# A change to a kernel

A Trainium2 kernel in raw Bass. Each change is traced through the code before it is run; then its result is given, and at the end why.

## The inputs

From the reference program:

~~~python
kernel_name = 'mk_seq_preln_d1_jaxref_r8_c1e600'
_drawn_inputs = setup_inputs
def setup_inputs(seed: int=0):
    np.random.seed(seed)
    _w = jnp.asarray
    def _L0_attn_setup():
        import jax, jax.numpy as jnp
        import numpy as np
        import math
        N_HEADS = 16
        def _rope_tables(seq_len, head_dim):
            pos = jnp.arange(seq_len, dtype=jnp.float32)
            freqs = jnp.exp(jnp.arange(0, head_dim, 2, dtype=jnp.float32) * (-math.log(10000.0) / head_dim))
            angles = pos[:, None] * freqs[None, :]
            cos_emb = jnp.zeros((seq_len, head_dim), jnp.float32).at[:, 0::2].set(jnp.cos(angles))
            sin_emb = jnp.zeros((seq_len, head_dim), jnp.float32).at[:, 1::2].set(jnp.sin(angles))
            return (cos_emb, sin_emb)
        key = jax.random.key(seed)
        ks = jax.random.split(key, 5)
        B, S, D = (2, 256, 128)
        scale = 1.0 / math.sqrt(D)
        return {'x': jax.random.normal(ks[0], (B, S, D), jnp.float32), 'Wq': jax.random.normal(ks[1], (D, D), jnp.float32) * scale, 'Wk': jax.random.normal(ks[2], (D, D), jnp.float32) * scale, 'Wv': jax.random.normal(ks[3], (D, D), jnp.float32) * scale, 'Wo': jax.random.normal(ks[4], (D, D), jnp.float32) * scale}
    _L0_attn_in = _L0_attn_setup()
    def _L0_ffn_setup():
        import jax, jax.numpy as jnp
        import numpy as np
        B, S, H, F, E = (4, 256, 128, 512, 8)
        key = jax.random.key(seed)
        ks = jax.random.split(key, 8)
        s = 1.0 / np.sqrt(H)
        sf = 1.0 / np.sqrt(F)
        return {'x': jax.random.normal(ks[0], (B, S, H), jnp.float32), 'wr': jax.random.uniform(ks[1], (H, E), jnp.float32, -s, s), 'br': jax.random.uniform(ks[2], (E,), jnp.float32, -s, s), 'w1': jax.random.uniform(ks[3], (E, H, F), jnp.float32, -s, s), 'b1': jax.random.uniform(ks[4], (E, F), jnp.float32, -s, s), 'w2': jax.random.uniform(ks[5], (E, F, H), jnp.float32, -sf, sf), 'b2': jax.random.uniform(ks[6], (E, H), jnp.float32, -sf, sf)}
    _L0_ffn_in = _L0_ffn_setup()
    _d = {'L0_attn_x': _L0_attn_in['x'], 'L0_attn_Wq': _L0_attn_in['Wq'], 'L0_attn_Wk': _L0_attn_in['Wk'], 'L0_attn_Wv': _L0_attn_in['Wv'], 'L0_attn_Wo': _L0_attn_in['Wo'], 'L0_ffn_wr': _L0_ffn_in['wr'], 'L0_ffn_br': _L0_ffn_in['br'], 'L0_ffn_w1': _L0_ffn_in['w1'], 'L0_ffn_b1': _L0_ffn_in['b1'], 'L0_ffn_w2': _L0_ffn_in['w2'], 'L0_ffn_b2': _L0_ffn_in['b2']}
    _x0 = _d['L0_attn_x']
    _d['L0_attn_x'] = jax.random.normal(jax.random.fold_in(jax.random.key(seed), 1), (4, 1024, 128), dtype=_x0.dtype)
    del _x0
    return _d
def setup_inputs(seed=0):
    import zlib
    import numpy as np
    out = dict(_drawn_inputs(seed))
    spreads = {}
    factors = {'L0_ffn_b1': 3.119}
    for name, (base, spread) in spreads.items():
        noise = np.random.default_rng([zlib.crc32(name.encode()), seed]).standard_normal(out[name].shape)
        drawn = base * np.exp(spread * noise) if base else spread * noise
        out[name] = jnp.asarray(drawn.astype(out[name].dtype))
    for name, factor in factors.items():
        out[name] = (out[name] * factor).astype(out[name].dtype)
    return out
~~~

## The kernel

This version passes the check below. Parts that the changes do not touch are left out, as marked.

~~~python
from contextlib import ExitStack
import numpy as np
import concourse.bass as bass
from concourse import mybir
F32 = mybir.dt.float32
F32R = mybir.dt.float32r
U32 = mybir.dt.uint32
I32 = mybir.dt.int32
BF16 = mybir.dt.bfloat16
ALU = mybir.AluOpType
ACT = mybir.ActivationFunctionType
AX_X = mybir.AxisListType.X
B, S, D = 4, 1024, 128
H, HD = 16, 8
E, F = 8, 512
EPS = 1e-5
P = 128
TILES = S // P
FC = F // P
G = 4
NG = H // G
NIT = B * NG
HALF = S // 2
STEPS = 2 * TILES
STACK = 4 * HD
SHIFT = STACK
ROWS = STACK + 2
NTILES = B * TILES
QK_SCALE = 1.0 / float(np.sqrt(HD))
HI_MASK = 0xFFFFF000
SBANKS = 3
LEAD = 7
QUAD = 32
BT = HALF // P
CAP = B * S + P
ROW = 2 * D + 1
NSLOT = B * S // P + E
def s_bank(par, n):
    return (n + par) % SBANKS
def s_last_user(i, par, n):
    if n >= SBANKS:
        return i * (STEPS * G) + (n - SBANKS + 1)
    last = max(m for m in range(STEPS * G) if s_bank(1 - par, m) == s_bank(par, n))
    return (i - 1) * (STEPS * G) + (last + 1)
def attention_ffn(nc, x, wq_t, wk_t, wv_t, wo_t, rope, ident, wr, br, w1, b1, w2, b2, tie, before, spare, plan, out):
    q_parts = nc.dram_tensor("q_parts", (NIT, 2, G * HD, S), F32).ap()
    k_parts = nc.dram_tensor("k_parts", (NIT, 2, G * HD, S), F32).ap()
    v_pad = nc.dram_tensor("v_pad", (NIT, P, TILES * G * QUAD), F32).ap()
    ctx_raw = nc.dram_tensor("ctx_raw", (2 * NIT, P, HALF), F32).ap()
    shift_rows = nc.dram_tensor("shift_rows", (2, QUAD, P), F32).ap()
    sorted_rows = nc.dram_tensor("sorted_rows", (E * CAP + P, ROW), F32).ap()
    with ExitStack() as ctx:
        def sb(name, shape, dt=F32):
            return ctx.enter_context(nc.sbuf_tensor(name, shape, dt))
        x_all = sb("x_all", [P, NTILES, D])
        ident_sb = sb("ident_sb", [P, P])
        row0 = sb("row0", [P, NSLOT], I32)
        expert = sb("expert", [P, NSLOT], I32)
        project_inputs(nc, x, wq_t, wk_t, wv_t, rope, ident, x_all, ident_sb, q_parts, k_parts, v_pad)
        attend(nc, q_parts, k_parts, v_pad, shift_rows, ctx_raw)
        route(nc, x_all, ident_sb, ctx_raw, wo_t, wr, br, tie, before, sorted_rows, spare, plan, row0, expert)
        expert_ffn(nc, ident_sb, sorted_rows, row0, expert, w1, b1, w2, b2, out)
NORM_STEPS = 7
def row_norms(dve, step, count, var_ready, sqrt_done, turn, src, stats, mv, rstd, tmp, gate):
    n = src.shape[1]
    dve.memset(gate, 0.0)
    for c in range(n):
        last = dve.bn_stats(stats[:, c, :], src[:, c, :])
# ... lines 69 to 72 left out
        last = dve.bn_aggr(mv[:, c, :], stats[:, c, :])
# ... lines 74 to 87 left out
def project_inputs(nc, x, wq_t, wk_t, wv_t, rope, ident, x_all, ident_sb, q_parts, k_parts, v_pad):
    with ExitStack() as ctx:
        def sb(name, shape, dt=F32):
            return ctx.enter_context(nc.sbuf_tensor(name, shape, dt))
        def ps(name, shape):
            return ctx.enter_context(nc.psum_tensor(name, shape, F32))
        def sem(name):
            return ctx.enter_context(nc.semaphore(name))
# ... lines 96 to 112 left out
        weights_in = sem("weights_in")
# ... lines 114 to 119 left out
        xt_done = sem("xt_done")
        xt_copied = sem("xt_copied")
# ... lines 122 to 161 left out
        def _(pool):
            nc.gpsimd.memset(v_stage[:], 0.0).then_inc(v_zeroed, 1)
            pool.wait_ge(v_zeroed, 1)
            ones = v_stage[:].rearrange("p g c (j w) -> p (g c j) w", w=QUAD)[:, :, HD:HD + 1]
            nc.gpsimd.memset(ones, 1.0).then_inc(v_zeroed, 1)
            def batch(b):
                for t in range(2):
                    pool.wait_ge(hi_done, 2 * b + t + 1)
                    pool.wait_ge(parts_out, b * (16 * NG * 4))
                    nc.gpsimd.tensor_tensor(qk_lo[:, t, :], qk_rot[:, t, :], qk_hi[:, t, :],
                                            ALU.subtract).then_inc(lo_done, 1)
            batch(0)
            with pool.Fori(1, B) as b:
                batch(b)
# ... lines 176 to 203 left out
        def _(act):
            act.wait_ge(v_zeroed, 2)
            def batch(b):
                act.wait_ge(var_ready, b + 1)
                nc.scalar.activation(norm_tmp[:], mv[:, :, 1], ACT.Sqrt).then_inc(sqrt_done, 1)
                act.wait_ge(xt_done, b + 1)
                act.wait_ge(v_done, b)
                nc.scalar.copy(xn_t[:], tp_ps[:]).then_inc(xt_copied, 1)
                act.wait_ge(v_done, b + 1)
                act.wait_ge(v_out, b * (16 * NG))
                for c in range(TILES):
                    dst = v_stage[:, :, c, :].rearrange("p g (j w) -> p g j w", w=QUAD)[:, :, :, 0:HD]
                    nc.scalar.copy(dst, v_ps[:, c, :].rearrange("p (g j w) -> p g j w", g=NG, w=HD)).then_inc(v_copied, 1)
            batch(0)
            with act.Fori(1, B) as b:
                batch(b)
        @block.tensor
        def _(pe):
            pe.wait_ge(weights_in, 16 * 5)
            def batch(b):
                pe.wait_ge(xn_ready, b + 1)
                pe.wait_ge(xt_copied, b)
                for c in range(TILES):
                    last = nc.tensor.transpose(tp_ps[:, c * P:(c + 1) * P], xn[:, c, :], ident_sb[:])
                last.then_inc(xt_done, 1)
                pe.wait_ge(xt_copied, b + 1)
                pe.wait_ge(rot_done, 2 * b)
                for t, done in enumerate((q_done, k_done)):
                    for h in range(2):
                        last = nc.tensor.matmul(qk_ps[:, t, h * HALF:(h + 1) * HALF], wqk_sb[:, t, :],
                                                xn_t[:, h * HALF:(h + 1) * HALF], start=True, stop=True)
                    last.then_inc(done, 1)
                pe.wait_ge(v_copied, b * TILES)
                for c in range(TILES):
                    last = nc.tensor.matmul(v_ps[:, c, :], xn_t[:, c * P:(c + 1) * P], wv_sb[:], start=True, stop=True)
                last.then_inc(v_done, 1)
            batch(0)
            with pe.Fori(1, B) as b:
                batch(b)
def attend(nc, q_parts, k_parts, v_pad, shift_rows, ctx_raw):
    with ExitStack() as ctx:
        def sb(name, shape, dt=F32):
            return ctx.enter_context(nc.sbuf_tensor(name, shape, dt))
        def ps(name, shape):
            return ctx.enter_context(nc.psum_tensor(name, shape, F32))
        def sem(name):
            return ctx.enter_context(nc.semaphore(name))
# ... lines 251 to 279 left out
        TILES_PER_IT = STEPS * G
        M_HALF = 16
# ... lines 282 to 292 left out
        LOAD = 16 * 16
        VLOAD = 16
        SHIFT_LOAD = 16 * 2
# ... lines 296 to 313 left out
            def iteration(i, par, last=False):
                if not last:
                    sp.wait_ge(m_free, 2 * M_HALF * (i + 1))
                    load_stacks(sp, (i + 2) % NIT, max_q[par], max_k[par], max_in[par])
                    if not (isinstance(i, int) and i == 0):
                        sp.wait_ge(pv_done, STEPS * i)
                    load_stacks(sp, i + 1, exp_q[1 - par], exp_k[1 - par], exp_in[1 - par])
                    sp.dma_start(v_sb[1 - par][:].rearrange("p c j w -> p (c j w)"),
                                 v_pad[bass.ds(i + 1, 1)].rearrange("o p f -> (o p) f")).then_inc(exp_in[1 - par], VLOAD)
                store_shift(sp, i, 1, par)
                sp.wait_ge(ctx_copied, 2 * i + 1)
                sp.dma_start(ctx_raw[bass.ds(2 * i, 1)].rearrange("o p s -> (o p) s"), ctx_sb[0][:]).then_inc(ctx_out[0], 16)
                if not last:
                    store_shift(sp, i + 1, 0, 1 - par)
                sp.wait_ge(ctx_copied, 2 * i + 2)
                sp.dma_start(ctx_raw[bass.ds(2 * i + 1, 1)].rearrange("o p s -> (o p) s"), ctx_sb[1][:]).then_inc(ctx_out[1], 16)
# ... lines 330 to 338 left out
        def _(pool):
            for p in range(2):
                nc.gpsimd.memset(max_q[p][:], 0.0).then_inc(filled, 1)
                nc.gpsimd.memset(max_k[p][:], 0.0).then_inc(filled, 1)
                nc.gpsimd.memset(exp_q[p][:], 0.0).then_inc(filled, 1)
                nc.gpsimd.memset(exp_k[p][:], 0.0).then_inc(filled, 1)
                pool.wait_ge(filled, 8 * p + 4)
                for j in range(G):
                    row = 64 * (j % 2) + SHIFT
                    nc.gpsimd.memset(exp_k[p][row:row + QUAD, j, :], 1.0).then_inc(filled, 1)
                pool.wait_ge(filled, 8 * p + 8)
# ... lines 350 to 383 left out
            def iteration(i, par, first=False):
                for t in range(STEPS):
                    if not (first and t < 2):
                        act.wait_ge(pv_done, STEPS * i + t - 1)
                    for j in range(G):
                        n = G * t + j
                        act.wait_ge(s_ready, TILES_PER_IT * i + n + 1)
                        nc.scalar.activation(probs[t % 2][:, j, :], s_ps[s_bank(par, n)][:], ACT.Exp,
                                             scale=QK_SCALE).then_inc(exp_done, 1)
                    if t == TILES:
                        copy_ctx(i, 0)
                    if t == 0 and not first:
                        copy_ctx(i - 1, 1)
# ... lines 397 to 439 left out
            def iteration(i, par, first=False, last=False):
                for t in range(STEPS):
                    hf = t // TILES
                    probs_v(i, par, t, first)
                    for k in range(G):
                        n = G * t + LEAD + k
                        if not (last and n >= TILES_PER_IT):
                            score_tile(i, par, n)
                        if k < 2 and not last:
                            if t == 0 and k == 0:
                                pe.wait_ge(max_in[1 - par], (i + 2 + par) * (LOAD // 2))
                            max_pair(i + 1, 1 - par, hf, 2 * (t % TILES) + k)
# ... lines 452 to 461 left out
def route(nc, x_all, ident_sb, ctx_raw, wo_t, wr, br, tie, before, sorted_rows, spare, plan, row0_out, expert_out):
    with ExitStack() as ctx:
        def sb(name, shape, dt=F32):
            return ctx.enter_context(nc.sbuf_tensor(name, shape, dt))
        def ps(name, shape):
            return ctx.enter_context(nc.psum_tensor(name, shape, F32))
        def sem(name):
            return ctx.enter_context(nc.semaphore(name))
# ... lines 470 to 475 left out
        spare_sb = sb("spare_sb", [P, ROW])
        caps_sb = sb("caps_sb", [P, E + 2 + NSLOT + NTILES])
# ... lines 478 to 487 left out
        rows = [sb(f"rows{p}", [P, BT, ROW]) for p in range(2)]
# ... lines 489 to 517 left out
        gate_set = sem("gate_set3")
        gated = sem("gated3")
# ... lines 520 to 544 left out
        NB = 2 * B
        N_INPUTS = 16 * 7
        ROUTE_STEPS = 8
        SENT = 16 * BT
        @block.sync
        def _(sp):
            for dst, src in ((wo_sb, wo_t), (wr_sb, wr), (br_sb, br), (tie_sb, tie), (before_f, before),
                             (spare_sb, spare), (caps_sb, plan)):
                sp.dma_start(dst[:], src).then_inc(inputs_in, 16)
            halves = ctx_raw.rearrange("(b g h) p s -> b h p g s", b=B, h=2)
            def load(b, h):
                if not (isinstance(b, int) and b == 0):
                    sp.wait_ge(heads_t, 2 * b + h - 1)
                sp.dma_start(raw[h][:], halves[bass.ds(b, 1), h].rearrange("o p g s -> (o p) g s")).then_inc(raw_in[h], 16)
            for h in range(2):
                load(0, h)
            with sp.Fori(1, B) as b:
                for h in range(2):
                    load(b, h)
        @block.gpsimd
        def _(pool):
            nc.gpsimd.memset(gate_pool[:], 0.0).then_inc(gate_set, 1)
            pool.wait_ge(gate_set, 1)
            def send(b, h):
                k = 2 * b + h
                pool.wait_ge(slot_ready, k + 1)
                pool.wait_ge(gated, k)
                nc.gpsimd.tensor_tensor(gate_pool[:, 1:2], gate_pool[:, 0:1], gate_pool[:, 0:1], ALU.add).then_inc(gated, 1)
                for c in range(BT):
                    nc.gpsimd.indirect_dma_start(sorted_rows, bass.IndirectOffsetOnAxis(ap=slot[h][:, c:c + 1], axis=0),
                                                 rows[h][:, c, :], None).then_inc(sent[h], 16)
            for h in range(2):
                send(0, h)
            with pool.Fori(1, B) as b:
                for h in range(2):
                    send(b, h)
            pool.wait_ge(pads_ready, 1)
            for e in range(E + 1):
                nc.gpsimd.indirect_dma_start(sorted_rows, bass.IndirectOffsetOnAxis(ap=pad[:, e:e + 1], axis=0),
                                             spare_sb[:], None).then_inc(pads_sent, 16)
            for h in range(2):
                pool.wait_ge(sent[h], SENT * B)
            pool.wait_ge(pads_sent, 16 * (E + 1))
        @block.vector
        def _(dve):
# ... lines 590 to 594 left out
            def residual(b, h):
# ... lines 596 to 607 left out
                nc.vector.tensor_tensor(rows[h][:, :, D:2 * D], o_ps[:], x_all[:, bass.ds(2 * BT * b + BT * h, BT), :],
                                        ALU.add).then_inc(res_ready, 1)
                dve.wait_ge(res_ready, k + 1)
                row_norms(nc.vector, norm_step, k * (NORM_STEPS + 1) + 1, var_ready, sqrt_done, k,
                          rows[h][:, :, D:2 * D], stats, mv, rstd[:, :], norm_tmp[:, :], gate[:, :])
                nc.vector.tensor_copy(rows[h][:, :, 2 * D:2 * D + 1], tokens_of(b, h))
# ... lines 614 to 617 left out
            def tokens_of(b, h):
                return tokens[:, bass.ds(2 * BT * b + BT * h, BT)].unsqueeze(2)
            def choose(b, h):
# ... lines 621 to 643 left out
                nc.vector.tensor_copy(taken_bf[:], taken[:]).then_inc(plan_step, 1)
                nc.vector.tensor_reduce(slot_f[:], place[:], AX_X, ALU.add).then_inc(plan_step, 1)
                dve.wait_ge(plan_step, 3 * k + 3)
                if not (isinstance(b, int) and b == 0):
                    dve.wait_ge(sent[h], SENT * b)
                nc.vector.tensor_copy(slot[h][:], slot_f[:]).then_inc(slot_ready, 1)
            tokens = caps_sb_tokens(caps_sb)
# ... lines 651 to 696 left out
        def _(act):
            def first(b, h):
                k = 2 * b + h
                act.wait_ge(mixed_tp, k + 1)
                nc.scalar.copy(mixed_t[:], a_ps[:]).then_inc(mixed_copied, 1)
                act.wait_ge(var_ready, k + 1)
                nc.scalar.activation(norm_tmp[:], mv[:, :, 1], ACT.Sqrt).then_inc(sqrt_done, 1)
            def second(b, h):
                act.wait_ge(xn_tp, 2 * b + h + 1)
                nc.scalar.copy(xn_t[:], n_ps[:]).then_inc(xn_copied, 1)
            first(0, 0)
            second(0, 0)
            first(0, 1)
            with act.Fori(1, B) as b:
                second(b - 1, 1)
                first(b, 0)
                second(b, 0)
                first(b, 1)
            second(B - 1, 1)
        @block.tensor
        def _(pe):
# ... lines 718 to 768 left out
            pe.wait_ge(slot_ready, NB)
            nc.tensor.matmul(count_ps, before_sb[:, 1, :], taken_bf[:], start=True, stop=True).then_inc(count_ready, 1)
def caps_sb_tokens(caps_sb):
    return caps_sb[:, E + 2 + NSLOT:]
def expert_ffn(nc, ident_sb, sorted_rows, row0, expert, w1, b1, w2, b2, out):
    with ExitStack() as ctx:
        def sb(name, shape, dt=F32):
            return ctx.enter_context(nc.sbuf_tensor(name, shape, dt))
        def ps(name, shape):
            return ctx.enter_context(nc.psum_tensor(name, shape, F32))
        def sem(name):
            return ctx.enter_context(nc.semaphore(name))
        w1_sb = sb("w1_sb", [P, E, F])
        w2_sb = sb("w2_sb", [P, E, FC, D])
        b1_sb = sb("b1_sb", [P, E, F])
        b2_sb = sb("b2_sb", [P, E, D])
        tile = [sb(f"tile{p}", [P, ROW]) for p in range(2)]
        x_t = [sb(f"x_t{p}", [P, P]) for p in range(2)]
        pre = [sb(f"pre{p}", [P, F]) for p in range(2)]
        hid = [sb(f"hid{p}", [P, F]) for p in range(2)]
        hid_t = [sb(f"hid_t{p}", [P, FC, P]) for p in range(2)]
        with_b2 = sb("with_b2", [P, D])
        gate_pool = sb("gate_pool4", [P, 2])
        final = [sb(f"final{p}", [P, D]) for p in range(2)]
        token = [sb(f"token{p}", [P, 1], U32) for p in range(2)]
        xt_ps = ps("xt4_ps", [P, F])
        h_ps = [ps(f"h_ps{p}", [P, F]) for p in range(2)]
        ht_ps = [ps(f"ht_ps{p}", [P, FC, P]) for p in range(2)]
        y_ps = [ps(f"y_ps{p}", [P, F]) for p in range(2)]
        w_in = sem("w_in")
        gate_set = sem("gate_set4")
        gated = sem("gated4")
        tile_in = [sem(f"tile_in{p}") for p in range(2)]
        xt_done = sem("xt4_done")
        xt_copied = sem("xt4_copied")
        h_ready = sem("h_ready")
        pre_ready = sem("pre_ready")
        hid_ready = sem("hid_ready")
        ht_ready = sem("ht_ready")
        ht_copied = sem("ht_copied")
        y_ready = sem("y_ready")
        b2_added = sem("b2_added")
        final_ready = sem("final_ready")
        token_ready = sem("token_ready")
        stored = [sem(f"stored{p}") for p in range(2)]
        block = ctx.enter_context(nc.Block())
        N_W = 16 * 4
        def later(t):
            return not (isinstance(t, int) and t < 2)
        def run(eng, tile_pair):
            tile_pair(0)
            with eng.Fori(1, NSLOT // 2) as pair:
                tile_pair(pair)
        @block.sync
        def _(sp):
            sp.dma_start(w1_sb[:], w1.rearrange("e h f -> h e f")).then_inc(w_in, 16)
            sp.dma_start(b1_sb[:], b1.rearrange("(o e) f -> o e f", o=1).to_broadcast([P, E, F])).then_inc(w_in, 16)
            sp.dma_start(w2_sb[:], w2.rearrange("e (c p) h -> p e c h", p=P)).then_inc(w_in, 16)
            sp.dma_start(b2_sb[:], b2.rearrange("(o e) f -> o e f", o=1).to_broadcast([P, E, D])).then_inc(w_in, 16)
            def tiles(pair):
                for p in range(2):
                    first = sp.value_load(row0[0:1, bass.ds(2 * pair + p, 1)], min_val=0, max_val=E * CAP)
                    if later(2 * pair + p):
                        sp.wait_ge(final_ready, 2 * pair + p - 1)
                        sp.wait_ge(token_ready, 2 * pair + p - 1)
                    sp.dma_start(tile[p][:], sorted_rows[bass.ds(first, P), :]).then_inc(tile_in[p], 16)
            run(sp, tiles)
        @block.gpsimd
        def _(pool):
            nc.gpsimd.memset(gate_pool[:], 0.0).then_inc(gate_set, 1)
            pool.wait_ge(gate_set, 1)
            def tiles(pair):
                for p in range(2):
                    pool.wait_ge(final_ready, 2 * pair + p + 1)
                    pool.wait_ge(token_ready, 2 * pair + p + 1)
                    pool.wait_ge(gated, 2 * pair + p)
                    nc.gpsimd.tensor_tensor(gate_pool[:, 1:2], gate_pool[:, 0:1], gate_pool[:, 0:1], ALU.add).then_inc(gated, 1)
                    nc.gpsimd.indirect_dma_start(out, bass.IndirectOffsetOnAxis(ap=token[p][:, 0:1], axis=0), final[p][:], None,
                                                 bounds_check=B * S - 1, oob_is_err=False).then_inc(stored[p], 16)
            run(pool, tiles)
            for p in range(2):
                pool.wait_ge(stored[p], 16 * (NSLOT // 2))
        @block.vector
        def _(dve):
            def front(pair, p):
                t = 2 * pair + p
                e = dve.value_load(expert[0:1, bass.ds(t, 1)], min_val=0, max_val=E - 1)
                dve.wait_ge(h_ready, t + 1)
                if later(t):
                    dve.wait_ge(hid_ready, t - 1)
                nc.vector.tensor_tensor(pre[p][:], h_ps[p][:], b1_sb[:, bass.ds(e, 1), :].rearrange("p o f -> p (o f)"),
                                        ALU.add).then_inc(pre_ready, 1)
            def back(pair, p):
                t = 2 * pair + p
                e = dve.value_load(expert[0:1, bass.ds(t, 1)], min_val=0, max_val=E - 1)
                dve.wait_ge(ht_ready, t + 1)
                if later(t):
                    dve.wait_ge(y_ready, t - 1)
                nc.vector.tensor_copy(hid_t[p][:], ht_ps[p][:]).then_inc(ht_copied, 1)
                if later(t):
                    dve.wait_ge(stored[p], 16 * pair)
                nc.vector.tensor_copy(token[p][:], tile[p][:, 2 * D:2 * D + 1]).then_inc(token_ready, 1)
                dve.wait_ge(y_ready, t + 1)
                nc.vector.tensor_tensor(with_b2[:], y_ps[p][:, 0:D], b2_sb[:, bass.ds(e, 1), :].rearrange("p o f -> p (o f)"),
                                        ALU.add).then_inc(b2_added, 1)
                dve.wait_ge(b2_added, t + 1)
                nc.vector.tensor_tensor(final[p][:], with_b2[:], tile[p][:, D:2 * D], ALU.add).then_inc(final_ready, 1)
            dve.wait_ge(w_in, N_W)
            front(0, 0)
            front(0, 1)
            back(0, 0)
            with dve.Fori(1, NSLOT // 2) as pair:
                front(pair, 0)
                back(pair - 1, 1)
                front(pair, 1)
                back(pair, 0)
            back(NSLOT // 2 - 1, 1)
        @block.scalar
        def _(act):
            def tiles(pair):
                for p in range(2):
                    t = 2 * pair + p
                    act.wait_ge(xt_done, t + 1)
                    if later(t):
                        act.wait_ge(h_ready, t - 1)
                    nc.scalar.copy(x_t[p][:], xt_ps[:, p * P:(p + 1) * P]).then_inc(xt_copied, 1)
                    act.wait_ge(pre_ready, t + 1)
                    if later(t):
                        act.wait_ge(ht_ready, t - 1)
                    nc.scalar.activation(hid[p][:], pre[p][:], ACT.Gelu).then_inc(hid_ready, 1)
            run(act, tiles)
        @block.tensor
        def _(pe):
            def up(pair, p):
                t = 2 * pair + p
                e = pe.value_load(expert[0:1, bass.ds(t, 1)], min_val=0, max_val=E - 1)
                pe.wait_ge(tile_in[p], 16 * (pair + 1))
                if later(t):
                    pe.wait_ge(xt_copied, t)
                nc.tensor.transpose(xt_ps[:, p * P:(p + 1) * P], tile[p][:, 0:D], ident_sb[:]).then_inc(xt_done, 1)
                pe.wait_ge(xt_copied, t + 1)
                if later(t):
                    pe.wait_ge(pre_ready, t - 1)
                nc.tensor.matmul(h_ps[p][:], x_t[p][:], w1_sb[:, bass.ds(e, 1), :].rearrange("p o f -> p (o f)"),
                                 start=True, stop=True).then_inc(h_ready, 1)
            def down(pair, p):
                t = 2 * pair + p
                e = pe.value_load(expert[0:1, bass.ds(t, 1)], min_val=0, max_val=E - 1)
                pe.wait_ge(hid_ready, t + 1)
                if later(t):
                    pe.wait_ge(ht_copied, t - 1)
                for f in range(FC):
                    last = nc.tensor.transpose(ht_ps[p][:, f, :], hid[p][:, f * P:(f + 1) * P], ident_sb[:])
                last.then_inc(ht_ready, 1)
                pe.wait_ge(ht_copied, t + 1)
                if later(t):
                    pe.wait_ge(b2_added, t - 1)
                for f in range(FC):
                    last = nc.tensor.matmul(y_ps[p][:, 0:D], hid_t[p][:, f, :], w2_sb[:, bass.ds(e, 1), f, :].rearrange("p o d -> p (o d)"),
                                            start=(f == 0), stop=(f == FC - 1))
                last.then_inc(y_ready, 1)
            pe.wait_ge(w_in, N_W)
            up(0, 0)
            up(0, 1)
            down(0, 0)
            with pe.Fori(1, NSLOT // 2) as pair:
                up(pair, 0)
                down(pair - 1, 1)
                up(pair, 1)
                down(pair, 0)
            down(NSLOT // 2 - 1, 1)
def rope_table():
    exponent = np.arange(0, HD, 2, dtype=np.float32) * np.float32(-np.log(10000.0) / HD)
    freqs = np.exp(exponent.astype(np.float64)).astype(np.float32)
    angles = np.arange(S, dtype=np.float32)[:, None] * freqs[None, :]
    table = np.zeros((HD, S), np.float32)
    table[0::2] = np.cos(angles).T
    table[1::2] = -np.sin(angles).T
    return np.tile(table, (H, 1))
def plan_constants():
    lines = np.concatenate([np.arange(E + 1) * CAP, [0], np.arange(NSLOT) * P, np.arange(NTILES) * P])
    plan = np.tile(lines.astype(np.float32), (P, 1))
    plan[:, E + 1] += np.arange(P)
    plan[:, E + 2 + NSLOT:] += np.arange(P)[:, None]
    return plan
def kernel(L0_attn_x, L0_attn_Wq, L0_attn_Wk, L0_attn_Wv, L0_attn_Wo, L0_ffn_wr, L0_ffn_br, L0_ffn_w1, L0_ffn_b1,
# ... lines 955 to 957 left out
    rows = (np.arange(D) // HD) * HD + (np.arange(D) % HD) // 2 * 2
    arrays = {
# ... lines 960 to 974 left out
        "spare": np.concatenate([np.zeros((P, 2 * D), np.float32), np.full((P, ROW - 2 * D), 2.0 * B * S, np.float32)], axis=1),
# ... lines 976 to 979 left out
    aps = {name: nc.dram_tensor(name, a.shape, mybir.dt.from_np(a.dtype), kind="ExternalInput").ap()
           for name, a in arrays.items()}
    out = nc.dram_tensor("out", (B * S, D), F32, kind="ExternalOutput").ap()
# ... lines 983 to 986 left out
~~~

## The check

Each version is built for the chip and then run in the instruction-level simulator with its race detector on. The run must end, and the outputs must be finite and agree with the reference within bounds. A version can fail by a data race, a semaphore race, a deadlock, NaN or inf, wrong values, a read of memory that it has not written, or a refusal by the build. The simulator fills memory that was never written with NaN and refuses most reads of bytes that still belong to an earlier tile. The race detector takes semaphore waits and drains, with what follows from them, as order. Queue order serves between TensorE's matmuls and transposes, except in the row-tile case below; on another engine it does not order a compute instruction's write after an earlier compute instruction's read, whatever the distance. It also counts as data races, when nothing orders them, two engines on one PSUM bank and 32-partition quadrant, reads included; two matmuls from different row tiles of one tiling mode into one bank and quadrant; and two Pool instructions in which different Q7 cores both read or both write the same 16 partitions, the cores being counted from each operand's start partition. A wait on an engine's compute instruction covers its earlier compute instructions. Most reads of SBUF or PSUM bytes last written under another tensor's name are refused, padding included.

## Change 1, to the kernel above

~~~diff
--- before.py
+++ after.py
@@ -35,6 +35,7 @@
 CAP = B * S + P
 ROW = 2 * D + 1
 NSLOT = B * S // P + E
+BUFS = 4
 def s_bank(par, n):
     return (n + par) % SBANKS
 def s_last_user(i, par, n):
@@ -42,7 +43,7 @@
         return i * (STEPS * G) + (n - SBANKS + 1)
     last = max(m for m in range(STEPS * G) if s_bank(1 - par, m) == s_bank(par, n))
     return (i - 1) * (STEPS * G) + (last + 1)
-def attention_ffn(nc, x, wq_t, wk_t, wv_t, wo_t, rope, ident, wr, br, w1, b1, w2, b2, tie, before, spare, plan, out):
+def attention_ffn(nc, x, wq_t, wk_t, wv_t, wo_t, rope, ident, wr, br, w1, b1, w2, b2, tie, before, spare, plan, tokens, out):
     q_parts = nc.dram_tensor("q_parts", (NIT, 2, G * HD, S), F32).ap()
     k_parts = nc.dram_tensor("k_parts", (NIT, 2, G * HD, S), F32).ap()
     v_pad = nc.dram_tensor("v_pad", (NIT, P, TILES * G * QUAD), F32).ap()
@@ -58,8 +59,15 @@
         expert = sb("expert", [P, NSLOT], I32)
         project_inputs(nc, x, wq_t, wk_t, wv_t, rope, ident, x_all, ident_sb, q_parts, k_parts, v_pad)
         attend(nc, q_parts, k_parts, v_pad, shift_rows, ctx_raw)
-        route(nc, x_all, ident_sb, ctx_raw, wo_t, wr, br, tie, before, sorted_rows, spare, plan, row0, expert)
-        expert_ffn(nc, ident_sb, sorted_rows, row0, expert, w1, b1, w2, b2, out)
+        w1_sb = sb("w1_sb", [P, E, F])
+        w2_sb = sb("w2_sb", [P, E, FC, D])
+        b1_sb = sb("b1_sb", [P, E, F])
+        b2_sb = sb("b2_sb", [P, E, D])
+        weights = ((w1_sb, w1.rearrange("e h f -> h e f")), (w2_sb, w2.rearrange("e (c p) h -> p e c h", p=P)),
+                   (b1_sb, b1.rearrange("(o e) f -> o e f", o=1).to_broadcast([P, E, F])),
+                   (b2_sb, b2.rearrange("(o e) f -> o e f", o=1).to_broadcast([P, E, D])))
+        route(nc, x_all, ident_sb, ctx_raw, wo_t, wr, br, tie, before, sorted_rows, spare, plan, tokens, weights, row0, expert)
+        expert_ffn(nc, ident_sb, w1_sb, w2_sb, b1_sb, b2_sb, sorted_rows, row0, expert, out)
 NORM_STEPS = 7
 def row_norms(dve, step, count, var_ready, sqrt_done, turn, src, stats, mv, rstd, tmp, gate):
     n = src.shape[1]
@@ -459,7 +467,7 @@
                 iteration(2 * pair + 1, 1)
                 iteration(2 * pair + 2, 0)
             iteration(NIT - 1, 1, last=True)
-def route(nc, x_all, ident_sb, ctx_raw, wo_t, wr, br, tie, before, sorted_rows, spare, plan, row0_out, expert_out):
+def route(nc, x_all, ident_sb, ctx_raw, wo_t, wr, br, tie, before, sorted_rows, spare, plan, tokens, weights, row0_out, expert_out):
     with ExitStack() as ctx:
         def sb(name, shape, dt=F32):
             return ctx.enter_context(nc.sbuf_tensor(name, shape, dt))
@@ -474,7 +482,8 @@
         before_f = sb("before_f", [P, 2, P])
         before_sb = sb("before_sb", [P, 2, P], BF16)
         spare_sb = sb("spare_sb", [P, ROW])
-        caps_sb = sb("caps_sb", [P, E + 2 + NSLOT + NTILES])
+        caps_sb = sb("caps_sb", [P, E + 2 + NSLOT])
+        tokens_sb = sb("tokens_sb", [P, NTILES], U32)
         raw = [sb(f"raw{p}", [P, NG, HALF]) for p in range(2)]
         inv_sum = sb("inv_sum", [P, BT * H])
         mixed = sb("mixed", [P, BT * H, HD])
@@ -515,6 +524,7 @@
         rank_ps = r_ps[:, BT * E:2 * BT * E].rearrange("p (c e) -> p c e", e=E)
         count_ps = r_ps[:, 2 * BT * E:2 * BT * E + E]
         inputs_in = sem("inputs_in3")
+        weights_in = sem("weights_in")
         gate_set = sem("gate_set3")
         gated = sem("gated3")
         raw_in = [sem(f"raw_in{p}") for p in range(2)]
@@ -543,13 +553,13 @@
         plan_step = sem("plan_step")
         block = ctx.enter_context(nc.Block())
         NB = 2 * B
-        N_INPUTS = 16 * 7
+        N_INPUTS = 16 * 8
         ROUTE_STEPS = 8
         SENT = 16 * BT
         @block.sync
         def _(sp):
             for dst, src in ((wo_sb, wo_t), (wr_sb, wr), (br_sb, br), (tie_sb, tie), (before_f, before),
-                             (spare_sb, spare), (caps_sb, plan)):
+                             (spare_sb, spare), (caps_sb, plan), (tokens_sb, tokens)):
                 sp.dma_start(dst[:], src).then_inc(inputs_in, 16)
             halves = ctx_raw.rearrange("(b g h) p s -> b h p g s", b=B, h=2)
             def load(b, h):
@@ -558,9 +568,12 @@
                 sp.dma_start(raw[h][:], halves[bass.ds(b, 1), h].rearrange("o p g s -> (o p) g s")).then_inc(raw_in[h], 16)
             for h in range(2):
                 load(0, h)
+            for dst, src in weights:
+                sp.dma_start(dst[:], src).then_inc(weights_in, 16)
             with sp.Fori(1, B) as b:
                 for h in range(2):
                     load(b, h)
+            sp.wait_ge(weights_in, 16 * len(weights))
         @block.gpsimd
         def _(pool):
             nc.gpsimd.memset(gate_pool[:], 0.0).then_inc(gate_set, 1)
@@ -610,13 +623,13 @@
                 dve.wait_ge(res_ready, k + 1)
                 row_norms(nc.vector, norm_step, k * (NORM_STEPS + 1) + 1, var_ready, sqrt_done, k,
                           rows[h][:, :, D:2 * D], stats, mv, rstd[:, :], norm_tmp[:, :], gate[:, :])
-                nc.vector.tensor_copy(rows[h][:, :, 2 * D:2 * D + 1], tokens_of(b, h))
+                nc.vector.tensor_copy(rows[h][:, :, 2 * D:ROW].bitcast(U32), tokens_of(b, h))
                 for c in range(BT):
                     last = nc.vector.tensor_scalar(rows[h][:, c, 0:D], rows[h][:, c, D:2 * D], mv[:, c, 0:1], rstd[:, c:c + 1],
                                                    ALU.subtract, ALU.mult)
                 last.then_inc(xn_ready, 1)
             def tokens_of(b, h):
-                return tokens[:, bass.ds(2 * BT * b + BT * h, BT)].unsqueeze(2)
+                return tokens_sb[:, bass.ds(2 * BT * b + BT * h, BT)].unsqueeze(2)
             def choose(b, h):
                 k = 2 * b + h
                 s = ROUTE_STEPS * k
@@ -647,7 +660,6 @@
                 if not (isinstance(b, int) and b == 0):
                     dve.wait_ge(sent[h], SENT * b)
                 nc.vector.tensor_copy(slot[h][:], slot_f[:]).then_inc(slot_ready, 1)
-            tokens = caps_sb_tokens(caps_sb)
             residual(0, 0)
             residual(0, 1)
             choose(0, 0)
@@ -768,9 +780,8 @@
             rank_rows(B - 1, 1)
             pe.wait_ge(slot_ready, NB)
             nc.tensor.matmul(count_ps, before_sb[:, 1, :], taken_bf[:], start=True, stop=True).then_inc(count_ready, 1)
-def caps_sb_tokens(caps_sb):
-    return caps_sb[:, E + 2 + NSLOT:]
-def expert_ffn(nc, ident_sb, sorted_rows, row0, expert, w1, b1, w2, b2, out):
+def expert_ffn(nc, ident_sb, w1_sb, w2_sb, b1_sb, b2_sb, sorted_rows, row0, expert, out):
+    UP, TURN, DOWN = 1, 2, 3
     with ExitStack() as ctx:
         def sb(name, shape, dt=F32):
             return ctx.enter_context(nc.sbuf_tensor(name, shape, dt))
@@ -778,27 +789,23 @@
             return ctx.enter_context(nc.psum_tensor(name, shape, F32))
         def sem(name):
             return ctx.enter_context(nc.semaphore(name))
-        w1_sb = sb("w1_sb", [P, E, F])
-        w2_sb = sb("w2_sb", [P, E, FC, D])
-        b1_sb = sb("b1_sb", [P, E, F])
-        b2_sb = sb("b2_sb", [P, E, D])
-        tile = [sb(f"tile{p}", [P, ROW]) for p in range(2)]
-        x_t = [sb(f"x_t{p}", [P, P]) for p in range(2)]
+        row_in = [sb(f"row_in{p}", [P, D]) for p in range(BUFS)]
+        row_res = [sb(f"row_res{p}", [P, ROW - D]) for p in range(BUFS)]
+        x_t = [sb(f"x_t{p}", [P, P]) for p in range(BUFS)]
         pre = [sb(f"pre{p}", [P, F]) for p in range(2)]
         hid = [sb(f"hid{p}", [P, F]) for p in range(2)]
         hid_t = [sb(f"hid_t{p}", [P, FC, P]) for p in range(2)]
-        with_b2 = sb("with_b2", [P, D])
+        base = [sb(f"base{p}", [P, D]) for p in range(2)]
+        final = [sb(f"final{p}", [P, D]) for p in range(BUFS)]
         gate_pool = sb("gate_pool4", [P, 2])
-        final = [sb(f"final{p}", [P, D]) for p in range(2)]
-        token = [sb(f"token{p}", [P, 1], U32) for p in range(2)]
-        xt_ps = ps("xt4_ps", [P, F])
+        xt_ps = [ps(f"xt4_ps{p}", [P, F]) for p in range(2)]
         h_ps = [ps(f"h_ps{p}", [P, F]) for p in range(2)]
         ht_ps = [ps(f"ht_ps{p}", [P, FC, P]) for p in range(2)]
         y_ps = [ps(f"y_ps{p}", [P, F]) for p in range(2)]
-        w_in = sem("w_in")
         gate_set = sem("gate_set4")
         gated = sem("gated4")
-        tile_in = [sem(f"tile_in{p}") for p in range(2)]
+        in_loaded = [sem(f"in_loaded{p}") for p in range(BUFS)]
+        res_loaded = [sem(f"res_loaded{p}") for p in range(BUFS)]
         xt_done = sem("xt4_done")
         xt_copied = sem("xt4_copied")
         h_ready = sem("h_ready")
@@ -807,136 +814,143 @@
         ht_ready = sem("ht_ready")
         ht_copied = sem("ht_copied")
         y_ready = sem("y_ready")
-        b2_added = sem("b2_added")
+        base_ready = sem("base_ready")
         final_ready = sem("final_ready")
-        token_ready = sem("token_ready")
-        stored = [sem(f"stored{p}") for p in range(2)]
+        stored = [sem(f"stored{p}") for p in range(BUFS)]
         block = ctx.enter_context(nc.Block())
-        N_W = 16 * 4
-        def later(t):
-            return not (isinstance(t, int) and t < 2)
-        def run(eng, tile_pair):
-            tile_pair(0)
-            with eng.Fori(1, NSLOT // 2) as pair:
-                tile_pair(pair)
+        TURNS = NSLOT // BUFS
+        def exists(turn, t):
+            return not isinstance(turn, int) or 0 <= t < NSLOT
+        def beyond(t, n):
+            return not isinstance(t, int) or t >= n
+        def steps(eng, step):
+            for turn in range(2):
+                for s in range(BUFS):
+                    step(turn, s)
+            with eng.Fori(2, TURNS) as turn:
+                for s in range(BUFS):
+                    step(turn, s)
+            for s in range(DOWN):
+                step(TURNS, s)
+        def tile(turn, s, lag):
+            return BUFS * turn + (s - lag), (s - lag) % BUFS, turn + (s - lag) // BUFS
+        def expert_of(eng, t):
+            return eng.value_load(expert[0:1, bass.ds(t, 1)], min_val=0, max_val=E - 1)
         @block.sync
         def _(sp):
-            sp.dma_start(w1_sb[:], w1.rearrange("e h f -> h e f")).then_inc(w_in, 16)
-            sp.dma_start(b1_sb[:], b1.rearrange("(o e) f -> o e f", o=1).to_broadcast([P, E, F])).then_inc(w_in, 16)
-            sp.dma_start(w2_sb[:], w2.rearrange("e (c p) h -> p e c h", p=P)).then_inc(w_in, 16)
-            sp.dma_start(b2_sb[:], b2.rearrange("(o e) f -> o e f", o=1).to_broadcast([P, E, D])).then_inc(w_in, 16)
-            def tiles(pair):
-                for p in range(2):
-                    first = sp.value_load(row0[0:1, bass.ds(2 * pair + p, 1)], min_val=0, max_val=E * CAP)
-                    if later(2 * pair + p):
-                        sp.wait_ge(final_ready, 2 * pair + p - 1)
-                        sp.wait_ge(token_ready, 2 * pair + p - 1)
-                    sp.dma_start(tile[p][:], sorted_rows[bass.ds(first, P), :]).then_inc(tile_in[p], 16)
-            run(sp, tiles)
+            def step(turn, s):
+                t, p, use = tile(turn, s, 0)
+                if exists(turn, t):
+                    first = sp.value_load(row0[0:1, bass.ds(t, 1)], min_val=0, max_val=E * CAP)
+                    if beyond(t, BUFS):
+                        sp.wait_ge(xt_done, t - BUFS + 1)
+                    sp.dma_start(row_in[p][:], sorted_rows[bass.ds(first, P), 0:D]).then_inc(in_loaded[p], 16)
+                t, p, use = tile(turn, s, DOWN)
+                if exists(turn, t):
+                    first = sp.value_load(row0[0:1, bass.ds(t, 1)], min_val=0, max_val=E * CAP)
+                    if beyond(t, BUFS):
+                        sp.wait_ge(stored[p], 16 * use)
+                    sp.dma_start(row_res[p][:], sorted_rows[bass.ds(first, P), D:ROW]).then_inc(res_loaded[p], 16)
+            steps(sp, step)
         @block.gpsimd
         def _(pool):
             nc.gpsimd.memset(gate_pool[:], 0.0).then_inc(gate_set, 1)
             pool.wait_ge(gate_set, 1)
-            def tiles(pair):
-                for p in range(2):
-                    pool.wait_ge(final_ready, 2 * pair + p + 1)
-                    pool.wait_ge(token_ready, 2 * pair + p + 1)
-                    pool.wait_ge(gated, 2 * pair + p)
+            def step(turn, s):
+                t, p, use = tile(turn, s, DOWN)
+                if exists(turn, t):
+                    pool.wait_ge(final_ready, t + 1)
+                    if beyond(t, 1):
+                        pool.wait_ge(gated, t)
                     nc.gpsimd.tensor_tensor(gate_pool[:, 1:2], gate_pool[:, 0:1], gate_pool[:, 0:1], ALU.add).then_inc(gated, 1)
-                    nc.gpsimd.indirect_dma_start(out, bass.IndirectOffsetOnAxis(ap=token[p][:, 0:1], axis=0), final[p][:], None,
+                    token = row_res[p][:, D:D + 1].bitcast(U32)
+                    nc.gpsimd.indirect_dma_start(out, bass.IndirectOffsetOnAxis(ap=token, axis=0), final[p][:], None,
                                                  bounds_check=B * S - 1, oob_is_err=False).then_inc(stored[p], 16)
-            run(pool, tiles)
-            for p in range(2):
-                pool.wait_ge(stored[p], 16 * (NSLOT // 2))
+            steps(pool, step)
+            for p in range(BUFS):
+                pool.wait_ge(stored[p], 16 * TURNS)
         @block.vector
         def _(dve):
-            def front(pair, p):
-                t = 2 * pair + p
-                e = dve.value_load(expert[0:1, bass.ds(t, 1)], min_val=0, max_val=E - 1)
-                dve.wait_ge(h_ready, t + 1)
-                if later(t):
-                    dve.wait_ge(hid_ready, t - 1)
-                nc.vector.tensor_tensor(pre[p][:], h_ps[p][:], b1_sb[:, bass.ds(e, 1), :].rearrange("p o f -> p (o f)"),
-                                        ALU.add).then_inc(pre_ready, 1)
-            def back(pair, p):
-                t = 2 * pair + p
-                e = dve.value_load(expert[0:1, bass.ds(t, 1)], min_val=0, max_val=E - 1)
-                dve.wait_ge(ht_ready, t + 1)
-                if later(t):
-                    dve.wait_ge(y_ready, t - 1)
-                nc.vector.tensor_copy(hid_t[p][:], ht_ps[p][:]).then_inc(ht_copied, 1)
-                if later(t):
-                    dve.wait_ge(stored[p], 16 * pair)
-                nc.vector.tensor_copy(token[p][:], tile[p][:, 2 * D:2 * D + 1]).then_inc(token_ready, 1)
-                dve.wait_ge(y_ready, t + 1)
-                nc.vector.tensor_tensor(with_b2[:], y_ps[p][:, 0:D], b2_sb[:, bass.ds(e, 1), :].rearrange("p o f -> p (o f)"),
-                                        ALU.add).then_inc(b2_added, 1)
-                dve.wait_ge(b2_added, t + 1)
-                nc.vector.tensor_tensor(final[p][:], with_b2[:], tile[p][:, D:2 * D], ALU.add).then_inc(final_ready, 1)
-            dve.wait_ge(w_in, N_W)
-            front(0, 0)
-            front(0, 1)
-            back(0, 0)
-            with dve.Fori(1, NSLOT // 2) as pair:
-                front(pair, 0)
-                back(pair - 1, 1)
-                front(pair, 1)
-                back(pair, 0)
-            back(NSLOT // 2 - 1, 1)
+            def step(turn, s):
+                t, p, use = tile(turn, s, UP)
+                if exists(turn, t):
+                    e = expert_of(dve, t)
+                    dve.wait_ge(h_ready, t + 1)
+                    if beyond(t, 2):
+                        dve.wait_ge(hid_ready, t - 1)
+                    nc.vector.tensor_tensor(pre[p % 2][:], h_ps[p % 2][:], b1_sb[:, bass.ds(e, 1), :].rearrange("p o f -> p (o f)"),
+                                            ALU.add).then_inc(pre_ready, 1)
+                t, p, use = tile(turn, s, TURN)
+                if exists(turn, t):
+                    dve.wait_ge(ht_ready, t + 1)
+                    if beyond(t, 2):
+                        dve.wait_ge(y_ready, t - 1)
+                    nc.vector.tensor_copy(hid_t[p % 2][:], ht_ps[p % 2][:]).then_inc(ht_copied, 1)
+                t, p, use = tile(turn, s, DOWN)
+                if exists(turn, t):
+                    e = expert_of(dve, t)
+                    dve.wait_ge(res_loaded[p], 16 * (use + 1))
+                    nc.vector.tensor_tensor(base[p % 2][:], row_res[p][:, 0:D], b2_sb[:, bass.ds(e, 1), :].rearrange("p o f -> p (o f)"),
+                                            ALU.add).then_inc(base_ready, 1)
+                    dve.wait_ge(base_ready, t + 1)
+                    dve.wait_ge(y_ready, t + 1)
+                    if beyond(t, BUFS):
+                        dve.wait_ge(stored[p], 16 * use)
+                    nc.vector.tensor_tensor(final[p][:], y_ps[p % 2][:, 0:D], base[p % 2][:], ALU.add).then_inc(final_ready, 1)
+            steps(dve, step)
         @block.scalar
         def _(act):
-            def tiles(pair):
-                for p in range(2):
-                    t = 2 * pair + p
+            def step(turn, s):
+                t, p, use = tile(turn, s, 0)
+                if exists(turn, t):
                     act.wait_ge(xt_done, t + 1)
-                    if later(t):
-                        act.wait_ge(h_ready, t - 1)
-                    nc.scalar.copy(x_t[p][:], xt_ps[:, p * P:(p + 1) * P]).then_inc(xt_copied, 1)
+                    if beyond(t, BUFS):
+                        act.wait_ge(h_ready, t - BUFS + 1)
+                    nc.scalar.copy(x_t[p][:], xt_ps[p % 2][:, 0:P]).then_inc(xt_copied, 1)
+                t, p, use = tile(turn, s, UP)
+                if exists(turn, t):
                     act.wait_ge(pre_ready, t + 1)
-                    if later(t):
+                    if beyond(t, 2):
                         act.wait_ge(ht_ready, t - 1)
-                    nc.scalar.activation(hid[p][:], pre[p][:], ACT.Gelu).then_inc(hid_ready, 1)
-            run(act, tiles)
+                    nc.scalar.activation(hid[p % 2][:], pre[p % 2][:], ACT.Gelu).then_inc(hid_ready, 1)
+            steps(act, step)
         @block.tensor
         def _(pe):
-            def up(pair, p):
-                t = 2 * pair + p
-                e = pe.value_load(expert[0:1, bass.ds(t, 1)], min_val=0, max_val=E - 1)
-                pe.wait_ge(tile_in[p], 16 * (pair + 1))
-                if later(t):
-                    pe.wait_ge(xt_copied, t)
-                nc.tensor.transpose(xt_ps[:, p * P:(p + 1) * P], tile[p][:, 0:D], ident_sb[:]).then_inc(xt_done, 1)
-                pe.wait_ge(xt_copied, t + 1)
-                if later(t):
-                    pe.wait_ge(pre_ready, t - 1)
-                nc.tensor.matmul(h_ps[p][:], x_t[p][:], w1_sb[:, bass.ds(e, 1), :].rearrange("p o f -> p (o f)"),
-                                 start=True, stop=True).then_inc(h_ready, 1)
-            def down(pair, p):
-                t = 2 * pair + p
-                e = pe.value_load(expert[0:1, bass.ds(t, 1)], min_val=0, max_val=E - 1)
-                pe.wait_ge(hid_ready, t + 1)
-                if later(t):
-                    pe.wait_ge(ht_copied, t - 1)
-                for f in range(FC):
-                    last = nc.tensor.transpose(ht_ps[p][:, f, :], hid[p][:, f * P:(f + 1) * P], ident_sb[:])
-                last.then_inc(ht_ready, 1)
-                pe.wait_ge(ht_copied, t + 1)
-                if later(t):
-                    pe.wait_ge(b2_added, t - 1)
-                for f in range(FC):
-                    last = nc.tensor.matmul(y_ps[p][:, 0:D], hid_t[p][:, f, :], w2_sb[:, bass.ds(e, 1), f, :].rearrange("p o d -> p (o d)"),
-                                            start=(f == 0), stop=(f == FC - 1))
-                last.then_inc(y_ready, 1)
-            pe.wait_ge(w_in, N_W)
-            up(0, 0)
-            up(0, 1)
-            down(0, 0)
-            with pe.Fori(1, NSLOT // 2) as pair:
-                up(pair, 0)
-                down(pair - 1, 1)
-                up(pair, 1)
-                down(pair, 0)
-            down(NSLOT // 2 - 1, 1)
+            def step(turn, s):
+                t, p, use = tile(turn, s, 0)
+                if exists(turn, t):
+                    pe.wait_ge(in_loaded[p], 16 * (use + 1))
+                    if beyond(t, 2):
+                        pe.wait_ge(xt_copied, t - 1)
+                    nc.tensor.transpose(xt_ps[p % 2][:, 0:P], row_in[p][:], ident_sb[:]).then_inc(xt_done, 1)
+                t, p, use = tile(turn, s, UP)
+                if exists(turn, t):
+                    e = expert_of(pe, t)
+                    pe.wait_ge(xt_copied, t + 1)
+                    if beyond(t, 2):
+                        pe.wait_ge(pre_ready, t - 1)
+                    nc.tensor.matmul(h_ps[p % 2][:], x_t[p][:], w1_sb[:, bass.ds(e, 1), :].rearrange("p o f -> p (o f)"),
+                                     start=True, stop=True).then_inc(h_ready, 1)
+                t, p, use = tile(turn, s, TURN)
+                if exists(turn, t):
+                    pe.wait_ge(hid_ready, t + 1)
+                    if beyond(t, 2):
+                        pe.wait_ge(ht_copied, t - 1)
+                    for f in range(FC):
+                        last = nc.tensor.transpose(ht_ps[p % 2][:, f, :], hid[p % 2][:, f * P:(f + 1) * P], ident_sb[:])
+                    last.then_inc(ht_ready, 1)
+                t, p, use = tile(turn, s, DOWN)
+                if exists(turn, t):
+                    e = expert_of(pe, t)
+                    pe.wait_ge(ht_copied, t + 1)
+                    if beyond(t, 2):
+                        pe.wait_ge(final_ready, t - 1)
+                    for f in range(FC):
+                        last = nc.tensor.matmul(y_ps[p % 2][:, 0:D], hid_t[p % 2][:, f, :],
+                                                w2_sb[:, bass.ds(e, 1), f, :].rearrange("p o d -> p (o d)"),
+                                                start=(f == 0), stop=(f == FC - 1))
+                    last.then_inc(y_ready, 1)
+            steps(pe, step)
 def rope_table():
     exponent = np.arange(0, HD, 2, dtype=np.float32) * np.float32(-np.log(10000.0) / HD)
     freqs = np.exp(exponent.astype(np.float64)).astype(np.float32)
@@ -946,11 +960,14 @@
     table[1::2] = -np.sin(angles).T
     return np.tile(table, (H, 1))
 def plan_constants():
-    lines = np.concatenate([np.arange(E + 1) * CAP, [0], np.arange(NSLOT) * P, np.arange(NTILES) * P])
+    lines = np.concatenate([np.arange(E + 1) * CAP, [0], np.arange(NSLOT) * P])
     plan = np.tile(lines.astype(np.float32), (P, 1))
     plan[:, E + 1] += np.arange(P)
-    plan[:, E + 2 + NSLOT:] += np.arange(P)[:, None]
     return plan
+def spare_rows():
+    rows = np.zeros((P, ROW), np.uint32)
+    rows[:, 2 * D] = 2 * B * S
+    return rows.view(np.float32)
 def kernel(L0_attn_x, L0_attn_Wq, L0_attn_Wk, L0_attn_Wv, L0_attn_Wo, L0_ffn_wr, L0_ffn_br, L0_ffn_w1, L0_ffn_b1,
            L0_ffn_w2, L0_ffn_b2):
     import concourse.bacc as bacc
@@ -972,7 +989,8 @@
         "b2": np.asarray(L0_ffn_b2),
         "tie": np.broadcast_to(np.arange(E, 0, -1, dtype=np.float32), (P, E)),
         "before": np.stack([np.triu(np.ones((P, P), np.float32), 1), np.ones((P, P), np.float32)], axis=1),
-        "spare": np.concatenate([np.zeros((P, 2 * D), np.float32), np.full((P, ROW - 2 * D), 2.0 * B * S, np.float32)], axis=1),
+        "spare": spare_rows(),
+        "tokens": (np.arange(NTILES) * P + np.arange(P)[:, None]).astype(np.uint32),
         "plan": plan_constants(),
     }
     arrays = {name: np.ascontiguousarray(a) for name, a in arrays.items()}
~~~

### Trace

1. Hunks in order.
   - `BUFS = 4` is added, and `attention_ffn` takes `tokens`.
   - `w1_sb`, `w2_sb`, `b1_sb` and `b2_sb` move out to `attention_ffn`, after `attend`.
   - `route` gets `tokens` and `weights`. `caps_sb` loses its last NTILES columns, `tokens_sb` (U32) is new, there is a semaphore "weights_in", and `N_INPUTS` becomes 16 * 8. Four weight loads are issued by sync and waited for at the end.
   - The token column is written through a U32 bitcast, and `caps_sb_tokens` goes.
   - `expert_ffn` becomes a four-stage software pipeline: `row_in`, `row_res`, `x_t` and `final` in 4 buffers; `pre`, `hid`, `hid_t` and `base` in 2; `xt_ps` in two banks; new semaphores.
   - `plan_constants`, `spare_rows` and the arrays "spare" and "tokens" follow.

2. Weights: who writes them, and who waits? Sync issues four DMAs with `.then_inc(weights_in, 16)` and ends with `sp.wait_ge(weights_in, 16 * len(weights))`, which is 64. They are first read in `expert_ffn`, after the `route` block ends, so the removed `w_in` waits are replaced by that wait plus the block boundary, the same boundary that carries `row0` and `expert`. The space is 16 + 16 + 16 + 4 = 52 KiB, beside `x_all` 16 KiB and visible `route` tensors of about 16 KiB (`raw`) and 8 KiB (`rows`), far from 208 KiB. The bytes may have been `attend`'s; `attend`'s closing waits are left out, so that end is not judged.

3. The string "weights_in" also names a semaphore of `project_inputs`. That one lives in an ExitStack that has closed by then, so the two are never held together. Whether a builder objects to a repeated semaphore name is not printed, and no printed line makes the name a key. This remains a small open risk.

4. Route inputs: the loop lists eight pairs, 8 * 16 = 128 = `N_INPUTS`. `caps_sb` is E + 2 + NSLOT = 8 + 2 + 40 = 50 columns, and `plan` is 9 + 1 + 40 = 50. `tokens_sb` is [128, 32], and the array is `arange(32)*128 + arange(128)[:, None]`, of that shape. Hidden uses of `caps_sb` are not guessed at.

5. Is the token still an integer at the store? `tensor_copy` goes from U32 to a U32 view [P, 4, 1] of `rows[h]`. Even if VectorE converted through fp32, that is exact below 2^24 by the Trainium skill's VectorE page, and tokens stay below 4096. The rows then move by DMA between tensors all declared F32, so no cast touches the small bit patterns. `row_res` has ROW - D = 129 columns, and column D = 128 holds row column 256, the token. Pads hold integer 8192, above `B * S - 1` = 4095, so the bounds check drops them. `row_norms` uses only D:2D and never sees the token.

6. The call in `kernel` is left out. A keyword call takes the new array "tokens"; its dictionary position differs from the signature's, so a positional one would not. The diff left that call alone, and nothing printed decides it.

7. Trip arithmetic. NSLOT = 40, TURNS = 10. `steps` runs turns 0 and 1 as integers, 2..9 in the loop, then turn 10 with s = 0, 1, 2.
   - At turn 0, s = 0, only lag 0 exists. At s = 3, lag 3 gives t = 0, p = 0, use = 0.
   - At turn 5, s = 1, lag 3: t = 18, p = (-2) % 4 = 2, use = 5 - 1 = 4, and 18 = 4*4 + 2.
   - At turn 10: lag 1 at s = 0 gives t = 39; lag 2 at s = 0, 1 gives 38, 39; lag 3 gives 37, 38, 39. Lag 0 gives 40 and more and is refused.
   The loop's smallest t is 8 - 3 = 5, so every symbolic `beyond` being true is correct. `p % 2` equals t % 2 because BUFS is even.

8. Loads. `row_in[p]` for t = 8 waits `xt_done` >= 5, which is the transpose of tile 4, its last reader. `row_res[p]` for t = 8 waits `stored[0]` >= 32, tiles 0 and 4. That store began after `final_ready` of tile 4, so `base` had read the row as well, and the token offsets were in use until the store ended. Can two DMAs on one slot semaphore overlap? The next `in_loaded[p]` needs the transpose of the previous tile, which waited for the full count; the next `res_loaded[p]` needs the store; the next `stored[p]` needs the row loaded after the previous store. One is in flight per semaphore.

9. PSUM: `xt_ps`, `h_ps`, `ht_ps` and `y_ps` take two 2 KiB banks each, eight in all. For tile t the PE waits are:
   - the transpose on `xt_copied` >= t - 1, tile t-2 copied;
   - up on `pre_ready` >= t - 1;
   - the hidden transposes on `ht_copied` >= t - 1;
   - down on `final_ready` >= t - 1.
   Each names tile t-2, the previous holder of the bank, and its only reader. Readers wait t + 1 of `xt_done`, `h_ready`, `ht_ready` and `y_ready`, so no bank is shared at one moment.

10. SBUF across engines. `x_t[p]` waits `h_ready` >= t - 3, the matmul of t-4, with four slots. `hid` waits `ht_ready` >= t - 1, `pre` waits `hid_ready` >= t - 1, and `hid_t` waits `y_ready` >= t - 1. `final[p]` waits `stored[p]` >= 16 * use, the store of t-4. All cover the former reader.

11. `base[t % 2]` has no explicit wait against its earlier reader, `final` of tile t-2 on the same engine. VectorE queue order does not serve for a write after a read. Does something cover it? In the preceding step the engine ran `dve.wait_ge(base_ready, t)` for tile t-1. That waits on the `base` instruction of tile t-1, issued after `final` of t-2, and a wait on an engine's compute instruction covers its earlier compute instructions. So by the time `base` of t is issued, that read is done; for t = 2, `base_ready` >= 2 covers `final` of 0. The read of `base` by `final` of t itself is closed by `base_ready` >= t + 1.

12. Deadlock, with step k on each engine. PE: transpose k, up k-1, hidden transposes k-2, down k-3. ACT: copy k, Gelu k-1. DVE: `pre` k-1, `hid_t` k-2, `base` and `final` k-3. PE's hidden transposes k-2 need Gelu k-2 (ACT step k-1), which needs `pre` k-2 (DVE step k-1), which needs up k-2 (PE step k-1). PE down k-3 needs `hid_t` k-3 (DVE step k-1), which needs the hidden transposes of PE step k-1. DVE `final` k-3 needs PE step k. PE up k-1 needs copy k-1 from ACT step k-1, whose `xt_done` comes from PE step k-1. Sync step k needs transpose k-4 and store k-7, the latter after down k-7 in PE step k-4. Every edge points to an earlier step or an earlier place in the same one, so no cycle forms.

13. Pool: `gated` >= t precedes each rewrite of `gate_pool[:, 1:2]`, and tile 0 follows the memset's `gate_set` wait. The token reaches Pool through `final_ready`, after DVE waited for `res_loaded`. The final wait is `stored[p]` >= 160 = 16 * 10, which is ten stores per slot.

14. Operands: `final` takes one PSUM input and one SBUF input, which is legal; `base` takes two SBUF inputs that both start at partition 0. Adding b2 to the residual first only reassociates an fp32 sum. There are more `value_load` calls from unrolling, each used at once.

15. Weighing: no fault follows from the printed lines. The riskiest new access is the rewrite of `base[p % 2]`, closed by `dve.wait_ge(base_ready, t + 1)` of the tile before. What remains is the repeated semaphore name, the unseen call and the unseen end of `attend`. The forecast is that the version passes.

Verdict before the run: it passes the check (chance of passing: 84 in 100).

### Result

The version passed the check.

## Why change 1 passed

A near version failed with a data race:

~~~text
PsumBankConflict: PSUM bank conflict (core 0): PE WRITE(xt4_ps) and the earlier Activation READ(xt4_ps) both use PSUM bank 0, partitions 0-31, and nothing orders them: the earlier instruction is Activation instruction #1121 and engine PE is only synchronized with Activation instructions through #1120.
Prior Instruction I-5751 : ACT TensorCopy wait:S[xt4_done]>=1 out=[dt.float32@x_t0_set:[[128, 128], [1, 128]]] in=[dt.float32@xt4_ps_set:[[512, 128], [1, 128]]]  update:S[xt4_copied]++1
[cut]
~~~

From that version to this one:

~~~diff
--- before.py
+++ after.py
@@ -799,8 +799,8 @@
         final = [sb(f"final{p}", [P, D]) for p in range(BUFS)]
         gate_pool = sb("gate_pool4", [P, 2])
-        xt_ps = ps("xt4_ps", [P, BUFS, P])
+        xt_ps = [ps(f"xt4_ps{p}", [P, F]) for p in range(2)]
         h_ps = [ps(f"h_ps{p}", [P, F]) for p in range(2)]
         ht_ps = [ps(f"ht_ps{p}", [P, FC, P]) for p in range(2)]
-        y_ps = ps("y_ps", [P, BUFS, D])
+        y_ps = [ps(f"y_ps{p}", [P, F]) for p in range(2)]
         gate_set = sem("gate_set4")
         gated = sem("gated4")
@@ -897,5 +897,5 @@
                     if beyond(t, BUFS):
                         dve.wait_ge(stored[p], 16 * use)
-                    nc.vector.tensor_tensor(final[p][:], y_ps[:, p, :], base[p % 2][:], ALU.add).then_inc(final_ready, 1)
+                    nc.vector.tensor_tensor(final[p][:], y_ps[p % 2][:, 0:D], base[p % 2][:], ALU.add).then_inc(final_ready, 1)
             steps(dve, step)
         @block.scalar
@@ -907,5 +907,5 @@
                     if beyond(t, BUFS):
                         act.wait_ge(h_ready, t - BUFS + 1)
-                    nc.scalar.copy(x_t[p][:], xt_ps[:, p, :]).then_inc(xt_copied, 1)
+                    nc.scalar.copy(x_t[p][:], xt_ps[p % 2][:, 0:P]).then_inc(xt_copied, 1)
                 t, p, use = tile(turn, s, UP)
                 if exists(turn, t):
@@ -921,7 +921,7 @@
                 if exists(turn, t):
                     pe.wait_ge(in_loaded[p], 16 * (use + 1))
-                    if beyond(t, BUFS):
-                        pe.wait_ge(xt_copied, t - BUFS + 1)
-                    nc.tensor.transpose(xt_ps[:, p, :], row_in[p][:], ident_sb[:]).then_inc(xt_done, 1)
+                    if beyond(t, 2):
+                        pe.wait_ge(xt_copied, t - 1)
+                    nc.tensor.transpose(xt_ps[p % 2][:, 0:P], row_in[p][:], ident_sb[:]).then_inc(xt_done, 1)
                 t, p, use = tile(turn, s, UP)
                 if exists(turn, t):
@@ -944,8 +944,8 @@
                     e = expert_of(pe, t)
                     pe.wait_ge(ht_copied, t + 1)
-                    if beyond(t, BUFS):
-                        pe.wait_ge(final_ready, t - BUFS + 1)
+                    if beyond(t, 2):
+                        pe.wait_ge(final_ready, t - 1)
                     for f in range(FC):
-                        last = nc.tensor.matmul(y_ps[:, p, :], hid_t[p % 2][:, f, :],
+                        last = nc.tensor.matmul(y_ps[p % 2][:, 0:D], hid_t[p % 2][:, f, :],
                                                 w2_sb[:, bass.ds(e, 1), f, :].rearrange("p o d -> p (o d)"),
                                                 start=(f == 0), stop=(f == FC - 1))
~~~

The easiest place to break is the PSUM bank of the input transpose. PE writes tile t while ScalarE still copies an earlier tile out.

The near version kept `xt_ps = ps("xt4_ps", [P, BUFS, P])`: 4 * 128 fp32 is 2 KiB, so all four slots lie in one bank. Its guard `xt_copied, t - BUFS + 1` protected the slot's bytes, not the bank. For tiles 1 to 3 this guard gave no wait. The message names PE's write and the Activation read `wait:S[xt4_done]>=1`, the copy of tile 0, on bank 0, partitions 0-31, unordered. PE's writer is not printed; it is likely the transpose of tile 1.

Here each parity has its own bank, `ps(f"xt4_ps{p}", [P, F])`, and `pe.wait_ge(xt_copied, t - 1)` means tile t-2, the bank's previous holder, has been copied. Tile t-1 sits in the other bank.

`y_ps` had the same shape and the matching guard on `final_ready`; it is now split alike, with `final_ready, t - 1`. No message shows a conflict there.

The rule, one bank and quadrant for one engine at a time, comes from the check and the PSUM page; the page has a collision raise an error and mostly corrupt a colliding read.

On a chip. No chip run of this version is shown, and a pass in the simulator leaves that open.

The trace in hindsight. The forecast was right. Step 9 decided it: eight banks, each reuse waiting for tile t-2's only reader. Recounted: t = 2 waits `xt_copied` >= 1, the copy of tile 0; t = 3 waits 2, tile 1; both hold.

Step 8 says "One is in flight per semaphore", which holds. Step 11's count also holds: `base` of t = 2 follows a wait for `base_ready` >= 2, issued after `final` of 0. Step 12's order has no cycle. 

Steps 2, 3, 4 and 6 left doubts on unseen lines or the builder: the end of `attend`, the repeated name "weights_in", other uses of `caps_sb` and the call in `kernel`. The pass settles these for the check.

To carry over. When a kernel gets more PSUM slots, check whether they share a 2 KiB bank and a quadrant: if they do and another engine reads one slot while PE writes the next, the wait must cover the last reader of that bank and quadrant, not just the slot's, unless the slots are given separate banks.
